# A change to a kernel

A Trainium2 kernel in raw Bass. Each change is traced through the code before it is run; then its result is given, and at the end why.

## The inputs

From the reference program:

~~~python
kernel_name = 'mk_xattn_ffn_d2_seqx_r4_66c015'
~~~

The reference program's inputs, by name, type and shape:

~~~text
x: float32 [2, 1024, 256]
ctx_768: float32 [2, 77, 192]
mask_BxS_bf1: bool [2, 1024]
mask_BxS2_bf1: bool [2, 77]
L0_xattn_Wq: float32 [256, 256]
L0_xattn_bq: float32 [256]
L0_xattn_Wkv: float32 [512, 192]
L0_xattn_bkv: float32 [512]
L0_xattn_Wo: float32 [256, 256]
L0_xattn_bo: float32 [256]
L0_ffn_Wg: float32 [8, 256]
L0_ffn_W1: float32 [8, 1024, 256]
L0_ffn_b1: float32 [8, 1024]
L0_ffn_Wo: float32 [256, 512]
L0_ffn_bo: float32 [256]
L1_xattn_Wq: float32 [256, 128]
L1_xattn_Wk: float32 [192, 128]
L1_xattn_Wv: float32 [192, 256]
L1_xattn_W_film_in: float32 [256, 512]
L1_xattn_b_film_in: float32 [512]
L1_xattn_W_film_out: float32 [256, 512]
L1_xattn_b_film_out: float32 [512]
L1_xattn_g_norm_in: float32 [256]
L1_xattn_b_norm_in: float32 [256]
L1_xattn_g_norm_out: float32 [256]
L1_xattn_b_norm_out: float32 [256]
L1_xattn_g_ffn: float32 [256]
L1_xattn_b_ffn: float32 [256]
L1_xattn_W1: float32 [256, 1024]
L1_xattn_b1: float32 [1024]
L1_xattn_W2: float32 [1024, 256]
L1_xattn_b2: float32 [256]
L1_xattn_log_dt: float32 [256]
L1_xattn_A_re: float32 [256, 64]
L1_xattn_A_im: float32 [256, 64]
L1_xattn_C_re: float32 [256, 64]
L1_xattn_C_im: float32 [256, 64]
L1_xattn_D_skip: float32 [256]
L1_xattn_mod_gate: float32 []
L1_ffn_w_gate: float32 [256, 8]
L1_ffn_w_expert: float32 [256, 256]
L1_ffn_b_expert: float32 [256]
~~~

## The kernel

This version passes the check below. Parts that the changes do not touch are left out, as marked.

~~~python
import math
from contextlib import ExitStack
import concourse.bass as bass
from concourse import mybir
P = 128
NB, L, D = 2, 1024, 256
NT, TB = NB * L // P, L // P
KD = D // P
BLK = 512
NBLK = NB * L // BLK
S2, DC = 77, 192
CC = DC // 2
H0, DH0 = 16, 16
HG = 8
GW = HG * S2
BW = GW // 2
NCH = 5
NE, HID0 = 8, 512
H1, DH1, TOPK = 4, 32, 32
SW = H1 * S2
NS = 64
R = 32
HID1 = 1024
CAP = 100.0
BIAS_ROW = 96
NSEL = 2
ST = (NSEL * NB * L + NE * (P - 1)) // P
FLOOR = -0.5 + 1.0 / 512
KCH, KPARTS = 4, 9
KW = 32
ARENA = 37360
BROWS = 2 * 32 + NE
HUGE = 1.0e30
TAKEN = -3.0e38
ROUND = 1.5 * 2.0 ** 23
EPS = 1e-5
# ... lines 37 to 40 left out
ALU = mybir.AluOpType
ACT = mybir.ActivationFunctionType
AX = mybir.AxisListType.X
ENGINES = ("sync", "scalar", "vector", "gpsimd", "tensor")
class Steps:
    def __init__(self, eng, sem):
        self.eng, self.sem, self.n = eng, sem, 0
    def done(self, ins):
        self.n += 1
        ins.then_inc(self.sem, 1)
    def settle(self):
        self.eng.wait_ge(self.sem, self.n)
def build(nc, d, out, last="F"):
    ctx = ExitStack()
    with ctx:
        def sb(name, shape, dt=F32):
            return ctx.enter_context(nc.sbuf_tensor(name, shape, dt))
        def sem(name):
            return ctx.enter_context(nc.semaphore(name))
        stages = "ABCDEF"[:"ABCDEF".index(last) + 1]
        ps = ctx.enter_context(nc.psum_tensor("ps", [P, 8, BLK], F32))
        X = sb("X", [P, NT, D])
        ident = sb("ident", [P, P])
# ... lines 64 to 69 left out
        sgn = sb("sgn", [P, 1])
# ... lines 71 to 85 left out
        mv = sb("mv", [P, 2 * TB, 2])
        rstd = sb("rstd", [P, 2 * TB])
        arena = sb("arena", [P, ARENA])
        class Region:
            def __init__(self, at=0):
                self.at = at
            def take(self, *dims):
                n = math.prod(dims)
                v = arena[:, self.at:self.at + n]
                self.at += n
                assert self.at <= ARENA, self.at
                names = "abcd"[:len(dims)]
                if len(dims) > 1:
                    kw = {c: k for c, k in zip(names, dims)}
                    v = v.rearrange(f"p ({' '.join(names)}) -> p {' '.join(names)}", **kw)
                return v
# ... lines 102 to 117 left out
        KT = rb.take(R, NS)
# ... lines 119 to 139 left out
        KS0r, KS0i, KSCr, KSCi = (rk.take(4, D) for _ in range(4))
        KS0n, KSCn = rk.take(D), rk.take(D)
        DF = rk.take(4, L)
# ... lines 143 to 147 left out
        rc = Region(keep_k)
        U, XIN = rc.take(NT, D), rc.take(NT, D)
        AT, VW = rc.take(NT * P), rc.take(NB, 2, 2 * D)
        keep_c = rc.at
        uT = rc.take(KD, L)
        wqk = rc.take(KD, NB, SW)
        kb1 = rc.take(NB, SW)
        vT1 = rc.take(KD, NB * S2)
        k1T = rc.take(NB * S2)
        maskb = rc.take(NB, SW)
        tmask = rc.take(NT)
        Sc, Rk, Ex = rc.take(2, SW), rc.take(2, SW), rc.take(2, SW)
        top = rc.take(2, H1, TOPK)
        smC = rc.take(2, 3, H1)
        a77 = rc.take(2, S2)
        xn = rc.take(2, D)
        KL = rc.take(L // P, D)
        rd = Region(keep_c)
        DI = rd.take(8, BLK)
        YF = rd.take(4, 4, D)
# ... lines 168 to 178 left out
        scr_z = nc.dram_tensor("scr_z", [NT * P, D], F32, kind="Internal").ap()
        scr_y = nc.dram_tensor("scr_y", [ST * P, D], F32, kind="Internal").ap()
        scr_k = nc.dram_tensor("scr_k", [L, D], F32, kind="Internal").ap()
        names = """x_in consts_in wA_in wB_in wC_in wE_in rows_in kparam_in dft_in
# ... lines 183 to 190 left out
            exC_in exC attn_ready AT_ps AT_sb film_ps xin_ready maskC vw_zero bfilm_in
# ... lines 192 to 197 left out
        def load(eng, dst, src, signal):
            eng.dma_start(dst, src).then_inc(s[signal], 16)
        def prow(name):
            return d[name].rearrange("(o d) -> o d", o=1).broadcast_to([P, D])
        def chunked(name, k):
            return d[name].rearrange("(k p) n -> p k n", k=k)
        block = ctx.enter_context(nc.Block())
        ends = {e: 0 for e in ENGINES}
        def stage_end(name, eng):
            ends[name] += 1
            eng.drain().then_inc(s["stage_end"], 1)
            eng.wait_ge(s["stage_end"], len(ENGINES) * ends[name])
        def ln_stats(v, own, src, n, at, signal, bs=0):
            for j in range(n):
                own.done(v.bn_stats(bstat[:, bs + j, :], src(j)))
            own.settle()
            for j in range(n):
                ins = v.bn_aggr(mv[:, at + j, :], bstat[:, bs + j, :])
            ins.then_inc(s[signal], 1)
        def ln_rstd(p, own, n, at, stats, count, signal):
            p.wait_ge(s[stats], count)
            own.done(p.tensor_scalar(rstd[:, at:at + n], mv[:, at:at + n, 1], EPS, None, ALU.add))
            own.settle()
            p.tensor_tensor(rstd[:, at:at + n], rstd[:, at:at + n], neghalf[:, 0:n], ALU.pow).then_inc(s[signal], 1)
        def normalise(v, dst, src, k):
            return v.tensor_scalar(dst, src, mv[:, k, 0:1], rstd[:, k:k + 1], ALU.subtract, ALU.mult)
        def chan(i, c):
            v = kp[:, i, :].rearrange("p (j c) -> p j c", j=2)[:, :, c * 16:(c + 1) * 16]
            return v.unsqueeze(3).broadcast_to([P, 2, 16, R])
        def bank(i, n=BLK):
            return ps[:, i, 0:n]
# ... lines 229 to 311 left out
        def _(pe):
            def mm(o, l, r, first, final):
                return pe.matmul(o, l, r, start=first, stop=final)
# ... lines 315 to 332 left out
            for b in range(NB):
# ... lines 334 to 352 left out
                NU = 2 * TB
# ... lines 354 to 410 left out
                def turn_x(u):
                    pe.wait_ge(s[f"gx{u % 2}"], 16 * (u // 2 + 1))
                    if u:
                        pe.wait_ge(s["xTg_sb"], u)
                    for k in range(KD):
                        ins = pe.transpose(ps[:, 6, k * P:(k + 1) * P],
                                           xg[:, u % 2, k * P:(k + 1) * P], ident[:])
                    ins.then_inc(s["xTg_ps"], 1)
# ... lines 419 to 466 left out
            if "C" in stages:
# ... lines 468 to 488 left out
                for b in range(NB):
                    for t in range(TB):
                        n = b * TB + t
                        pe.wait_ge(s["u_ready"], n + 1)
                        if n >= 2:
                            pe.wait_ge(s["uT_sb"], n - 1)
                        for k in range(KD):
                            ins = pe.transpose(ps[:, n % 2, k * P:(k + 1) * P], U[:, n, k * P:(k + 1) * P], ident[:])
                        ins.then_inc(s["uT_ps"], 1)
                    for step in range(TB + 1):
                        if step < TB:
                            n, t = b * TB + step, step
                            pe.wait_ge(s["uT_sb"], n + 1)
                            if n >= 2:
                                pe.wait_ge(s["sC_read"], n - 1)
                            for k in range(KD):
                                ins = mm(bank(2 + n % 2, SW), uT[:, k, t * P:(t + 1) * P], wqk[:, k, b, :], k == 0, k == KD - 1)
                            ins.then_inc(s["sC_ps"], 1)
                        if step >= 1:
                            n = b * TB + step - 1
                            pe.wait_ge(s["attn_ready"], n + 1)
                            if n:
                                pe.wait_ge(s["AT_sb"], n)
                            pe.transpose(ps[0:S2, 4, 0:P], a77[:, n % 2, :], ident[:]).then_inc(s["AT_ps"], 1)
                            pe.wait_ge(s["AT_sb"], n + 1)
                            if n >= 2:
                                pe.wait_ge(s["xin_ready"], n - 1)
                            mm(bank(6 + n % 2), AT[0:BIAS_ROW + 1, n * P:(n + 1) * P], VW[0:BIAS_ROW + 1, b, 0, :], True, True)\
                                .then_inc(s["film_ps"], 1)
                            if b == 0:
                                m = step - 1
                                if m == 0:
                                    pe.wait_ge(s["k_in"], 16)
                                    pe.wait_ge(s["dft_in"], 16)
                                else:
                                    pe.wait_ge(s["ks_done"], m)
                                for k in range(4):
                                    ins = mm(bank(5), DF[:, k, m * P:(m + 1) * P],
                                             KL.rearrange("p (j k) n -> p j k n", j=2)[:, :, k, :], k == 0, k == 3)
                                ins.then_inc(s["ks_ps"], 1)
# ... lines 529 to 560 left out
                def turn_E(i):
                    for t in range(4):
                        n = i * 4 + t
                        pe.wait_ge(s["zE_ready"], n + 1)
                        if n >= 2:
                            pe.wait_ge(s["xTE_sb"], n - 1)
                        for k in range(KD):
                            ins = pe.transpose(ps[:, n % 2, k * P:(k + 1) * P], xnE[:, t, k * P:(k + 1) * P], ident[:])
                        ins.then_inc(s["xTE_ps"], 1)
# ... lines 570 to 617 left out
        def _(a):
            own = Steps(a, s["own_a"])
            def copy(o, i):
                return a.activation(o, i, ACT.Copy)
# ... lines 622 to 633 left out
            for b in range(NB):
# ... lines 635 to 645 left out
                NU = 2 * TB
# ... lines 647 to 661 left out
            if "B" in stages:
# ... lines 663 to 675 left out
                own.done(a.activation(kp[:, 11, :], kp[:, 9, :], ACT.Sin, scale=-two_pi, bias=halfpi[:]))
                a.activation(kp[:, 12, :], kp[:, 7, :], ACT.Sin, scale=math.pi).then_inc(s["kp_exp"], 1)
                a.wait_ge(s["lgB_exp0"], 1)
                a.activation(rt[1], rt[0], ACT.Exp).then_inc(s["lgB_exp"], 1)
                def put_x(u):
                    a.wait_ge(s["xTg_ps"], u + 1)
                    if u >= 2:
                        a.wait_ge(s["h_ps"], u - 1)
                    copy(xTg[:, u % 2, :, :].rearrange("p k c -> p (k c)"), ps[:, 6, 0:D])\
                        .then_inc(s["xTg_sb"], 1)
                put_x(0)
                for st in range(ST + 2):
# ... lines 688 to 695 left out
                    if 0 <= st - 1 < ST:
                        u = st - 1
                        a.wait_ge(s["gT_ps"], u + 1)
                        if u >= 2:
                            a.wait_ge(s["yB_ps"], u - 1)
                        copy(gT[:, u % 2, :, :].rearrange("p f c -> p (f c)"), bank(4)).then_inc(s["gT_sb"], 1)
                    c, part = st // KPARTS, st % KPARTS
                    if 1 <= c <= KCH and part < 2:
# ... lines 704 to 713 left out
                    if c < KCH and part == 3:
                        a.wait_ge(s["kv_arg"], 2 * c + 2)
                        for mag in (Pr, Qr):
                            a.activation(mag, mag, ACT.Exp).then_inc(s["mag_ready"], 1)
                stage_end("scalar", a)
            if "C" in stages:
                a.wait_ge(s["prepC_ps"], 1)
                copy(k1T[:, :], bank(0, NB * S2)).then_inc(s["prepC_sb"], 1)
                for g in range(2):
                    a.wait_ge(s["prepC_ps"], 2 + g)
                    copy(vT1[:, g, :], bank(1 + g, NB * S2)).then_inc(s["prepC_sb"], 1)
                for b in range(NB):
                    for g in range(2):
                        a.wait_ge(s["prepC_ps"], 4 + 2 * b + g)
                        copy(wqk[:, g, b, :], bank(4 + 2 * b + g, SW)).then_inc(s["prepC_sb"], 1)
                for b in range(NB):
                    for t in range(TB):
                        n = b * TB + t
                        a.wait_ge(s["uT_ps"], n + 1)
                        if b and t == 0:
                            a.wait_ge(s["sC_ps"], TB)
                        copy(uT[:, :, t * P:(t + 1) * P], ps[:, n % 2, 0:D].rearrange("p (k c) -> p k c", k=KD))\
                            .then_inc(s["uT_sb"], 1)
                    for t in range(TB):
                        n = b * TB + t
                        a.wait_ge(s["exC_in"], n + 1)
                        a.activation(Ex[:, n % 2, :], Ex[:, n % 2, :], ACT.Exp).then_inc(s["exC"], 1)
                        a.wait_ge(s["AT_ps"], n + 1)
                        if n == 0:
                            a.wait_ge(s["maskC"], 1)
                        copy(AT[0:S2, n * P:(n + 1) * P], ps[0:S2, 4, 0:P]).then_inc(s["AT_sb"], 1)
                        if b == 0:
                            a.wait_ge(s["ks_ps"], t + 1)
                            copy((KS0r, KS0i)[t // 4][:, t % 4, :], ps[:, 5, 0:D]).then_inc(s["ks_sb"], 1)
                stage_end("scalar", a)
            if "D" in stages:
                for n in range(NB * 4):
                    a.wait_ge(s["xf_ps"], n + 1)
                    if n:
                        a.wait_ge(s["yf_ready"], n)
                    copy(XS, ps[:, 0:4, 0:D]).then_inc(s["xf_sb"], 1)
                stage_end("scalar", a)
            if "E" in stages:
                def put_xT(i):
                    for t in range(4):
                        a.wait_ge(s["xTE_ps"], i * 4 + t + 1)
                        if t == 0 and i:
                            a.wait_ge(s["hE_ps"], 8 * i)
                        copy(xT[:, :, t * P:(t + 1) * P], ps[:, t % 2, 0:D].rearrange("p (k c) -> p k c", k=KD))\
                            .then_inc(s["xTE_sb"], 1)
                def put_zTF(i):
                    for t in range(4):
                        a.wait_ge(s["zTF_ps"], i * 4 + t + 1)
                        if t == 0 and i:
                            a.wait_ge(s["yF_ps"], 4 * i)
                        copy(zTF[:, :, t * P:(t + 1) * P], ps[:, 6, 0:D].rearrange("p (k c) -> p k c", k=KD))\
                            .then_inc(s["zTF_sb"], 1)
                put_xT(0)
                for i in range(NBLK):
                    for f in range(HID1 // P):
# ... lines 774 to 777 left out
                        if f == 0 and i:
                            a.wait_ge(s["oE_ps"], 4 * i)
                        a.activation(hT[:, f, :], bank(2 + n % 2), ACT.Gelu, bias=b1p[:, f:f + 1]).then_inc(s["hE_sb"], 1)
                    if i + 1 < NBLK:
                        put_xT(i + 1)
                    if i and "F" in stages:
                        put_zTF(i - 1)
            if "F" in stages:
                put_zTF(NBLK - 1)
                a.wait_ge(s["lgF"], 1)
                a.activation(fs[:, 1], fs[:, 0], ACT.Exp).then_inc(s["lgF_exp"], 1)
        @block.gpsimd
        def _(p):
            own = Steps(p, s["own_p"])
            def add_oE(n):
                p.wait_ge(s["oE_ready"], n + 1)
                p.wait_ge(s["xbE"], n + 1)
                p.tensor_tensor(X[:, n, :], X[:, n, :], oE[:, n % 2, :], ALU.add).then_inc(s["xE_done"], 1)
# ... lines 796 to 800 left out
            for b in range(NB):
                ln_rstd(p, own, TB, 0, "lnA_stats", b + 1, "lnA_rstd")
                p.wait_ge(s["zA_ready"], (b + 1) * TB)
                for t in range(TB):
                    T = b * TB + t
# ... lines 806 to 841 left out
            if "C" in stages:
                own.done(p.memset(AT[:, :], 0.0))
                own.settle()
                p.memset(AT[BIAS_ROW:BIAS_ROW + 1, :], 1.0).then_inc(s["maskC"], 1)
                p.wait_ge(s["maskC"], 1)
                for b in range(NB):
                    ln_rstd(p, own, TB, 0, "lnC_stats", b + 1, "lnC_rstd")
                    ln_rstd(p, own, TB, TB, "lnU_stats", b + 1, "lnU_rstd")
                stage_end("gpsimd", p)
            if "D" in stages:
                for b in range(NB):
                    for m in range(4):
# ... lines 854 to 857 left out
                        kn = KS0n if m == 0 else KS0r[:, m, :]
                        p.tensor_tensor(pt_[:, 0, :], XS[:, 2, :], KS0r[:, m, :], ALU.mult).then_inc(s["pr_p"], 1)
                        p.tensor_tensor(pt_[:, 1, :], XS[:, 3, :], KS0i[:, m, :], ALU.mult).then_inc(s["pr_p"], 1)
                        p.tensor_tensor(pt_[:, 2, :], XS[:, 2, :], KS0i[:, m, :], ALU.mult).then_inc(s["pr_p"], 1)
                        p.tensor_tensor(pt_[:, 3, :], XS[:, 3, :], kn, ALU.mult).then_inc(s["pr_p"], 1)
                    p.wait_ge(s["xf_ps"], 4 * b + 4)
                    for t in range(TB):
                        T = b * TB + t
                        p.tensor_tensor(XIN[:, T, :], XIN[:, T, :], rows[:, DSKIP, :], ALU.mult).then_inc(s["xskip"], 1)
                stage_end("gpsimd", p)
            if "E" in stages:
# ... lines 869 to 886 left out
        def _(v):
            own = Steps(v, s["own_v"])
            def tt(o, x, y, op):
                own.done(v.tensor_tensor(o, x, y, op))
            def ts(o, x, c1, c2, op0, op1=ALU.bypass):
                own.done(v.tensor_scalar(o, x, c1, c2, op0, op1) if c2 is not None else v.tensor_scalar(o, x, c1, None, op0))
            def stt(o, x, c, y, op0, op1):
                return v.scalar_tensor_tensor(out=o, in0=x, scalar=c, in1=y, op0=op0, op1=op1)
            def bc(x, n):
                return x.unsqueeze(2).broadcast_to([x.shape[0], x.shape[1], n])
            def earlier_tiles(a, b, totals):
                own.done(v.memset(a, 0.0))
                own.settle()
                own.done(v.tensor_copy(a[:, 1:NT, :], totals[:, 0:NT - 1, :]))
                own.settle()
                shift = 1
                while shift < NT:
                    own.done(v.tensor_copy(b[:, 0:shift, :], a[:, 0:shift, :]))
                    tt(b[:, shift:NT, :], a[:, shift:NT, :], a[:, 0:NT - shift, :], ALU.add)
                    own.settle()
                    a, b, shift = b, a, 2 * shift
                return a
# ... lines 909 to 917 left out
            for b in range(NB):
# ... lines 919 to 924 left out
                NU = 2 * TB
                for step in range(NU + 4):
# ... lines 927 to 943 left out
                    if step >= 4 and step % 2 == 1:
                        T = b * TB + (step - 5) // 2
# ... lines 946 to 949 left out
            if "B" in stages:
# ... lines 951 to 970 left out
                ARE, AIM, CRE, CIM, LOGDT, DT, AR, TURN, TH, ABS, SIN, COS, SINH = range(13)
                q = lambda i: kp[:, i, :]
                def op(o, x, y, kind):
                    tt(q(o), q(x), q(y), kind)
                    own.settle()
                def turns(o, r, x):
                    ts(r, x, ROUND, -ROUND, ALU.add, ALU.add)
                    own.settle()
                    tt(o, x, r, ALU.subtract)
                    own.settle()
# ... lines 981 to 1025 left out
                def red(o, x, kind):
                    own.done(v.tensor_reduce(o, x, AX, kind))
                    own.settle()
                def tts(o, x, y, kind):
                    tt(o, x, y, kind)
                    own.settle()
                def recip(o, x):
                    own.done(v.reciprocal(o, x))
                    own.settle()
# ... lines 1035 to 1107 left out
                def turns4(o, r):
                    ts(r, o, ROUND, -ROUND, ALU.add, ALU.add)
                    own.settle()
                    tt(o, o, r, ALU.subtract)
                    own.settle()
                    return stt(r, o, -1.0, o, ALU.mult, ALU.max)
                def quads(x):
                    return x.rearrange("p (j c k) -> p j c k", j=2, k=R)
                def flat(x):
                    return x.rearrange("p c k -> p (c k)")
# ... lines 1118 to 1158 left out
                for T in range(NT):
                    v.wait_ge(s[f"gy{T % 2}"], 32 * (T // 2 + 1))
                    own.done(stt(X[:, T, :], yg[:, T % 2, 0, :], cw[:, 0, T:T + 1], X[:, T, :], ALU.mult, ALU.add))
                    own.settle()
                    stt(X[:, T, :], yg[:, T % 2, 1, :], cw[:, 1, T:T + 1], X[:, T, :], ALU.mult, ALU.add).then_inc(s["xB_done"], 1)
                stage_end("vector", v)
            if "C" in stages:
                v.wait_ge(s["wC_in"], 16 * 6)
                v.memset(VW[:], 0.0).then_inc(s["vw_zero"], 1)
                for b in range(NB):
                    ts(maskb[:, b, :].rearrange("p (h k) -> p h k", h=H1),
# ... lines 1170 to 1172 left out
                for b in range(NB):
                    v.tensor_tensor(kb1[:, b, :].rearrange("p (h k) -> p h k", h=H1),
                                    k1T[:, b * S2:(b + 1) * S2].unsqueeze(1).broadcast_to([P, H1, S2]),
                                    bc(mask32[:], S2), ALU.mult).then_inc(s["prepC_v"], 1)
                v.wait_ge(s["bfilm_in"], 16 * NB)
                for b in range(NB):
                    for io in range(2):
# ... lines 1180 to 1195 left out
                for b in range(NB):
                    ln_stats(v, own, lambda j: X[:, b * TB + j, :], TB, 0, "lnC_stats")
                    v.wait_ge(s["lnC_rstd"], b + 1)
                    for t in range(TB):
                        normalise(v, U[:, b * TB + t, :], X[:, b * TB + t, :], t).then_inc(s["u_ready"], 1)
                    v.wait_ge(s["u_ready"], (b + 1) * TB)
                    ln_stats(v, own, lambda j: U[:, b * TB + j, :], TB, TB, "lnU_stats")
                    v.wait_ge(s["lnU_rstd"], b + 1)
                    for step in range(TB + 1):
                        if step < TB:
                            n, par = b * TB + step, step % 2
                            S, Rr, E = Sc[:, par, :], Rk[:, par, :], Ex[:, par, :]
                            hv = lambda x: x.rearrange("p (h k) -> p h k", h=H1)
                            v.wait_ge(s["sC_ps"], n + 1)
                            stt(S, bank(2 + n % 2, SW), 1.0 / math.sqrt(DH1), maskb[:, b, :], ALU.mult, ALU.add)\
                                .then_inc(s["sC_read"], 1)
                            v.wait_ge(s["sC_read"], n + 1)
                            for r in range(TOPK // 8):
                                cur = S if r == 0 else Rr
                                for h in range(H1):
                                    own.done(v.max(top[:, par, h, 8 * r:8 * r + 8], hv(cur)[:, h, :]))
                                own.settle()
                                if r == 0:
                                    v.tensor_tensor(hv(E), hv(S), bc(top[:, par, :, 0], S2), ALU.subtract)\
                                        .then_inc(s["exC_in"], 1)
                                for h in range(H1):
                                    own.done(v.match_replace(hv(Rr)[:, h, :], top[:, par, h, 8 * r:8 * r + 8],
                                                             hv(cur)[:, h, :], TAKEN))
                                own.settle()
                            v.wait_ge(s["exC"], n + 1)
                            own.done(stt(E, Rr, TAKEN / 1.5, E, ALU.is_le, ALU.mult))
                            own.settle()
                            own.done(v.tensor_reduce(smC[:, par, 0, :], hv(E), AX, ALU.add))
                            own.settle()
                            own.done(v.reciprocal(smC[:, par, 1, :], smC[:, par, 0, :]))
                            own.settle()
                            ts(smC[:, par, 2, :], smC[:, par, 1, :], tmask[:, n:n + 1], None, ALU.mult)
                            own.settle()
                            tt(hv(E), hv(E), bc(smC[:, par, 2, :], S2), ALU.mult)
                            own.settle()
                            if n >= 2:
                                v.wait_ge(s["AT_ps"], n - 1)
                            v.tensor_reduce(a77[:, par, :], E.rearrange("p (h k) -> p k h", h=H1), AX, ALU.add)\
                                .then_inc(s["attn_ready"], 1)
                        if step >= 1:
                            n = b * TB + step - 1
                            par = n % 2
                            if b == 0:
                                m = step - 1
                                v.wait_ge(s["ks_sb"], m + 1)
                                stt((KSCr, KSCi)[m // 4][:, m % 4, :], (KS0r, KS0i)[m // 4][:, m % 4, :], sgn[:, 0:1],
                                    ps[:, 5, D:2 * D], ALU.mult, ALU.add).then_inc(s["ks_done"], 1)
                            own.done(normalise(v, xn[:, par, :], U[:, n, :], TB + step - 1))
                            own.settle()
                            v.wait_ge(s["film_ps"], n + 1)
                            tt(xn[:, par, :], xn[:, par, :], ps[:, 6 + n % 2, 0:D], ALU.mult)
                            own.settle()
                            v.tensor_tensor(XIN[:, n, :], xn[:, par, :], ps[:, 6 + n % 2, D:2 * D], ALU.add)\
                                .then_inc(s["xin_ready"], 1)
# ... lines 1255 to 1261 left out
            if "D" in stages:
                for b in range(NB):
                    for m in range(4):
# ... lines 1265 to 1268 left out
                        Y, T = (lambda r: YF[:, m, r, :]), (lambda r: tmpD[:, r, :])
# ... lines 1270 to 1283 left out
                    for t in range(TB):
                        n = b * TB + t
                        T = tmpD[:, 4 + n % 2, :]
# ... lines 1287 to 1296 left out
            if "E" in stages:
                v.wait_ge(s["b1p_ps"], 1)
                v.tensor_tensor(b1p, ps[:, 7, 0:HID1 // P], b1[:], ALU.add).then_inc(s["b1p_sb"], 1)
                ts(w1[:, 0, :], w1[:, 0, :], gb_ffn[:, 0, 0:1], None, ALU.mult)
                v.tensor_scalar(w1[:, 1, :], w1[:, 1, :], gb_ffn[:, 0, 1:2], None, ALU.mult).then_inc(s["w1s"], 1)
                def front_E(i):
                    ln_stats(v, own, lambda j: U[:, 4 * i + j, :], 4, 0, "lnE_stats")
                    v.wait_ge(s["lnE_rstd"], i + 1)
                    if i:
                        v.wait_ge(s["xTE_ps"], 4 * i)
                    for t in range(4):
                        normalise(v, xnE[:, t, :], U[:, 4 * i + t, :], t).then_inc(s["zE_ready"], 1)
                    for t in range(4):
                        own.done(v.tensor_tensor(U[:, 4 * i + t, :], U[:, 4 * i + t, :], rows[:, B2, :], ALU.add))
                    own.settle()
                def add_E(n):
                    v.wait_ge(s["oE_ps"], n + 1)
                    v.tensor_tensor(U[:, n, :], U[:, n, :], ps[:, 4 + n % 2, 0:D], ALU.add).then_inc(s["oE_read"], 1)
                    v.wait_ge(s["oE_read"], n + 1)
                    ln_stats(v, own, lambda j: U[:, n, :], 1, 8 + n % 2, "lnO_stats", bs=TB + n % 2)
                def norm_E(n):
                    v.wait_ge(s["lnO_rstd"], n + 1)
                    if n >= 2:
                        v.wait_ge(s["xE_done"], n - 1)
                    own.done(normalise(v, oE[:, n % 2, :], U[:, n, :], 8 + n % 2))
                    own.settle()
                    v.tensor_tensor(oE[:, n % 2, :], oE[:, n % 2, :], rows[:, GNO, :], ALU.mult).then_inc(s["oE_ready"], 1)
                def front_F(i):
                    v.wait_ge(s["xE_done"], 4 * i + 4)
                    ln_stats(v, own, lambda j: X[:, 4 * i + j, :], 4, 4, "lnF_stats", bs=4)
                    v.wait_ge(s["lnF_rstd"], i + 1)
                    if i:
                        v.wait_ge(s["zTF_ps"], 4 * i)
                    for t in range(4):
                        normalise(v, zF[:, t, :], X[:, 4 * i + t, :], 4 + t).then_inc(s["zF_ready"], 1)
                def back_F(i):
                    for t in range(4):
                        n = 4 * i + t
                        v.wait_ge(s["yF_ps"], n + 1)
                        tt(yF[:, n, :], ps[:, 7, 0:D], rows[:, BEXP, :], ALU.add)
                        v.tensor_copy(lg[:, n, :], ps[:, 7, D:D + NE]).then_inc(s["yF_sb"], 1)
# ... lines 1338 to 1381 left out
def host_inputs(inp):
    import numpy as np
    A = {k: np.ascontiguousarray(np.asarray(x)) for k, x in inp.items()}
# ... lines 1385 to 1392 left out
    o["c_desc8"] = np.tile(np.arange(NE, 0, -1, dtype=np.float32), (P, 4))
    o["c_ramps"] = np.tile(np.concatenate([R * np.arange(R), np.arange(R)]).astype(np.float32), (P, 1))
    N = L
# ... lines 1396 to 1406 left out
    def columns(*v):
        return np.concatenate([x.reshape(-1, P) for x in v]).T
# ... lines 1409 to 1415 left out
    o["c_iota"] = np.tile(np.arange(P, dtype=np.float32), (P, 1))
# ... lines 1417 to 1432 left out
def kernel(**inputs):
    import concourse.bacc as bacc
    from concourse.bass_utils import run_bass_kernel_spmd
    nc = bacc.Bacc("TRN2", target_bir_lowering=False, num_devices=1)
    arrays = host_inputs(inputs)
    d = {k: nc.dram_tensor(f"in_{k}", a.shape, mybir.dt.from_np(a.dtype), kind="ExternalInput").ap()
         for k, a in arrays.items()}
    out = nc.dram_tensor("out", (NB, L, D), F32, kind="ExternalOutput").ap()
    build(nc, d, out)
    r = run_bass_kernel_spmd(nc, [{f"in_{k}": a for k, a in arrays.items()}], core_ids=[0])
    return r.results[0]["out"]
~~~

## The check

Each version is built for the chip and then run in the instruction-level simulator with its race detector on. The run must end, and the outputs must be finite and agree with the reference within bounds. A version can fail by a data race, a semaphore race, a deadlock, NaN or inf, wrong values, a read of memory that it has not written, or a refusal by the build. The simulator fills memory that was never written with NaN and refuses most reads of bytes that still belong to an earlier tile.

## Change 1, to the kernel above

~~~diff
--- before.py
+++ after.py
@@ -28,7 +28,7 @@
 FLOOR = -0.5 + 1.0 / 512
 KCH, KPARTS = 4, 9
 KW = 32
-ARENA = 37360
+ARENA = 37328
 BROWS = 2 * 32 + NE
 HUGE = 1.0e30
 TAKEN = -3.0e38
@@ -83,8 +83,8 @@
         mgate = sb("mgate", [P, 1])
         tmask8, vmask8 = sb("tmask8", [P, NT], U8), sb("vmask8", [P, NB, S2], U8)
         bstat = sb("bstat", [P, TB + 2, 6])
-        mv = sb("mv", [P, 2 * TB, 2])
-        rstd = sb("rstd", [P, 2 * TB])
+        mv = sb("mv", [P, 3 * TB, 2])
+        rstd = sb("rstd", [P, 3 * TB])
         arena = sb("arena", [P, ARENA])
         class Region:
             def __init__(self, at=0):
@@ -149,17 +149,17 @@
         U, XIN = rc.take(NT, D), rc.take(NT, D)
         AT, VW = rc.take(NT * P), rc.take(NB, 2, 2 * D)
         keep_c = rc.at
-        uT = rc.take(KD, L)
+        uT = rc.take(2, KD, P)
         wqk = rc.take(KD, NB, SW)
+        filmS = Region(rc.at).take(2, 2 * D)
         kb1 = rc.take(NB, SW)
         vT1 = rc.take(KD, NB * S2)
         k1T = rc.take(NB * S2)
         maskb = rc.take(NB, SW)
         tmask = rc.take(NT)
         Sc, Rk, Ex = rc.take(2, SW), rc.take(2, SW), rc.take(2, SW)
-        top = rc.take(2, H1, TOPK)
-        smC = rc.take(2, 3, H1)
-        a77 = rc.take(2, S2)
+        top, topx = rc.take(2, H1, TOPK), rc.take(2, H1, TOPK)
+        smC = rc.take(2, 4, H1)
         xn = rc.take(2, D)
         KL = rc.take(L // P, D)
         rd = Region(keep_c)
@@ -188,7 +188,7 @@
             gx0 gx1 xTg_ps xTg_sb h_ps sig_ready g_ready gT_ps gT_sb yB_ps yB_ready ys0 ys1 gy0 gy1 xB_done
             kp_exp kp_par kv_arg mag_ready k_trig k_sin k_used k_ps k_sb k_out k_in w2_in wfilm_in ks_ps ks_sb ks_done
             lnC_stats lnC_rstd u_ready uT_ps uT_sb lnU_stats lnU_rstd prepC_ps prepC_sb prepC_v sC_ps sC_read
-            exC_in exC attn_ready AT_ps AT_sb film_ps xin_ready maskC vw_zero bfilm_in
+            top_neg top_full exC ex_sum rec_ready weighted xn_ready film_sb attn_ready AT_ps AT_sb film_ps xin_ready maskC vw_zero bfilm_in
             dfi_in xf_ps xf_sb xf_read pr_p pr_v yf_ready yd_ps xskip xt_ready
             lnE_stats lnE_rstd zE_ready xTE_ps xTE_sb b1p_ps b1p_sb w1s hE_ps hE_sb oE_ps oE_read
             lnO_stats lnO_rstd oE_ready xbE xE_done
@@ -486,46 +486,52 @@
                             ins = mm(ps[0:S2, 2 * b + io, :], vT1[:, g, b * S2:(b + 1) * S2], wfilm[:, g, io, :], g == 0, g == 1)
                         ins.then_inc(s["prepC_ps"], 1)
                 pe.wait_ge(s["prepC_v"], 6)
-                for b in range(NB):
-                    for t in range(TB):
-                        n = b * TB + t
-                        pe.wait_ge(s["u_ready"], n + 1)
+                def turn_u(n):
+                    pe.wait_ge(s["u_ready"], n + 1)
+                    if n >= 2:
+                        pe.wait_ge(s["uT_sb"], n - 1)
+                    for k in range(KD):
+                        ins = pe.transpose(ps[:, n % 2, k * P:(k + 1) * P], U[:, n, k * P:(k + 1) * P], ident[:])
+                    ins.then_inc(s["uT_ps"], 1)
+                def scores(n):
+                    pe.wait_ge(s["uT_sb"], n + 1)
+                    if n >= 2:
+                        pe.wait_ge(s["sC_read"], n - 1)
+                    for k in range(KD):
+                        ins = mm(bank(2 + n % 2, SW), uT[:, n % 2, k, :], wqk[:, k, n // TB, :], k == 0, k == KD - 1)
+                    ins.then_inc(s["sC_ps"], 1)
+                turn_u(0)
+                turn_u(1)
+                scores(0)
+                for step in range(NT + 1):
+                    if step + 2 < NT:
+                        turn_u(step + 2)
+                    if step + 1 < NT:
+                        scores(step + 1)
+                    if 1 <= step <= 8:
+                        m = step - 1
+                        if m == 0:
+                            pe.wait_ge(s["k_in"], 16)
+                            pe.wait_ge(s["dft_in"], 16)
+                        else:
+                            pe.wait_ge(s["ks_done"], m)
+                        for k in range(4):
+                            ins = mm(bank(5), DF[:, k, m * P:(m + 1) * P],
+                                     KL.rearrange("p (j k) n -> p j k n", j=2)[:, :, k, :], k == 0, k == 3)
+                        ins.then_inc(s["ks_ps"], 1)
+                    if step >= 1:
+                        n = step - 1
+                        pe.wait_ge(s["attn_ready"], n + 1)
+                        if n:
+                            pe.wait_ge(s["AT_sb"], n)
+                        for h in range(H1):
+                            ins = mm(ps[0:S2, 4, 0:P], Ex[:, n % 2, h * S2:(h + 1) * S2], ident[:], h == 0, h == H1 - 1)
+                        ins.then_inc(s["AT_ps"], 1)
+                        pe.wait_ge(s["AT_sb"], n + 1)
                         if n >= 2:
-                            pe.wait_ge(s["uT_sb"], n - 1)
-                        for k in range(KD):
-                            ins = pe.transpose(ps[:, n % 2, k * P:(k + 1) * P], U[:, n, k * P:(k + 1) * P], ident[:])
-                        ins.then_inc(s["uT_ps"], 1)
-                    for step in range(TB + 1):
-                        if step < TB:
-                            n, t = b * TB + step, step
-                            pe.wait_ge(s["uT_sb"], n + 1)
-                            if n >= 2:
-                                pe.wait_ge(s["sC_read"], n - 1)
-                            for k in range(KD):
-                                ins = mm(bank(2 + n % 2, SW), uT[:, k, t * P:(t + 1) * P], wqk[:, k, b, :], k == 0, k == KD - 1)
-                            ins.then_inc(s["sC_ps"], 1)
-                        if step >= 1:
-                            n = b * TB + step - 1
-                            pe.wait_ge(s["attn_ready"], n + 1)
-                            if n:
-                                pe.wait_ge(s["AT_sb"], n)
-                            pe.transpose(ps[0:S2, 4, 0:P], a77[:, n % 2, :], ident[:]).then_inc(s["AT_ps"], 1)
-                            pe.wait_ge(s["AT_sb"], n + 1)
-                            if n >= 2:
-                                pe.wait_ge(s["xin_ready"], n - 1)
-                            mm(bank(6 + n % 2), AT[0:BIAS_ROW + 1, n * P:(n + 1) * P], VW[0:BIAS_ROW + 1, b, 0, :], True, True)\
-                                .then_inc(s["film_ps"], 1)
-                            if b == 0:
-                                m = step - 1
-                                if m == 0:
-                                    pe.wait_ge(s["k_in"], 16)
-                                    pe.wait_ge(s["dft_in"], 16)
-                                else:
-                                    pe.wait_ge(s["ks_done"], m)
-                                for k in range(4):
-                                    ins = mm(bank(5), DF[:, k, m * P:(m + 1) * P],
-                                             KL.rearrange("p (j k) n -> p j k n", j=2)[:, :, k, :], k == 0, k == 3)
-                                ins.then_inc(s["ks_ps"], 1)
+                            pe.wait_ge(s["film_sb"], n - 1)
+                        mm(bank(6 + n % 2), AT[0:BIAS_ROW + 1, n * P:(n + 1) * P], VW[0:BIAS_ROW + 1, n // TB, 0, :], True, True)\
+                            .then_inc(s["film_ps"], 1)
                 stage_end("tensor", pe)
             if "D" in stages:
                 for b in range(NB):
@@ -726,25 +732,42 @@
                     for g in range(2):
                         a.wait_ge(s["prepC_ps"], 4 + 2 * b + g)
                         copy(wqk[:, g, b, :], bank(4 + 2 * b + g, SW)).then_inc(s["prepC_sb"], 1)
-                for b in range(NB):
-                    for t in range(TB):
-                        n = b * TB + t
-                        a.wait_ge(s["uT_ps"], n + 1)
-                        if b and t == 0:
-                            a.wait_ge(s["sC_ps"], TB)
-                        copy(uT[:, :, t * P:(t + 1) * P], ps[:, n % 2, 0:D].rearrange("p (k c) -> p k c", k=KD))\
-                            .then_inc(s["uT_sb"], 1)
-                    for t in range(TB):
-                        n = b * TB + t
-                        a.wait_ge(s["exC_in"], n + 1)
-                        a.activation(Ex[:, n % 2, :], Ex[:, n % 2, :], ACT.Exp).then_inc(s["exC"], 1)
-                        a.wait_ge(s["AT_ps"], n + 1)
-                        if n == 0:
-                            a.wait_ge(s["maskC"], 1)
-                        copy(AT[0:S2, n * P:(n + 1) * P], ps[0:S2, 4, 0:P]).then_inc(s["AT_sb"], 1)
-                        if b == 0:
-                            a.wait_ge(s["ks_ps"], t + 1)
-                            copy((KS0r, KS0i)[t // 4][:, t % 4, :], ps[:, 5, 0:D]).then_inc(s["ks_sb"], 1)
+                def put_uT(n):
+                    a.wait_ge(s["uT_ps"], n + 1)
+                    if n >= 2:
+                        a.wait_ge(s["sC_ps"], n - 1)
+                    copy(uT[:, n % 2, :, :].rearrange("p k c -> p (k c)"), ps[:, n % 2, 0:D]).then_inc(s["uT_sb"], 1)
+                put_uT(0)
+                put_uT(1)
+                for n in range(NT + 1):
+                    if n < NT:
+                        a.wait_ge(s["top_neg"], n + 1)
+                        if n >= 2:
+                            a.wait_ge(s["AT_ps"], n - 1)
+                        for h in range(H1):
+                            a.activation(Ex[:, n % 2, h * S2:(h + 1) * S2], Sc[:, n % 2, h * S2:(h + 1) * S2], ACT.Exp,
+                                         bias=smC[:, n % 2, 3, h:h + 1]).then_inc(s["exC"], 1)
+                        if n + 2 < NT:
+                            put_uT(n + 2)
+                        a.wait_ge(s["top_full"], n + 1)
+                        if n >= 2:
+                            a.wait_ge(s["ex_sum"], 4 * (n - 1))
+                        for h in range(H1):
+                            a.activation(topx[:, n % 2, h, :], top[:, n % 2, h, :], ACT.Exp, bias=smC[:, n % 2, 3, h:h + 1],
+                                         accum_out=smC[:, n % 2, 0, h:h + 1]).then_inc(s["ex_sum"], 1)
+                    if n:
+                        T = n - 1
+                        if T < TB:
+                            a.wait_ge(s["ks_ps"], T + 1)
+                            copy((KS0r, KS0i)[T // 4][:, T % 4, :], ps[:, 5, 0:D]).then_inc(s["ks_sb"], 1)
+                        a.wait_ge(s["AT_ps"], T + 1)
+                        if T == 0:
+                            a.wait_ge(s["maskC"], 2)
+                        copy(AT[0:S2, T * P:(T + 1) * P], ps[0:S2, 4, 0:P]).then_inc(s["AT_sb"], 1)
+                        a.wait_ge(s["film_ps"], T + 1)
+                        if T >= 2:
+                            a.wait_ge(s["xin_ready"], T - 1)
+                        copy(filmS[:, T % 2, :], bank(6 + T % 2)).then_inc(s["film_sb"], 1)
                 stage_end("scalar", a)
             if "D" in stages:
                 for n in range(NB * 4):
@@ -840,13 +863,37 @@
                             .then_inc(s[f"gy{T % 2}"], 16)
                 stage_end("gpsimd", p)
             if "C" in stages:
-                own.done(p.memset(AT[:, :], 0.0))
-                own.settle()
+                p.memset(AT[:, :], 0.0).then_inc(s["maskC"], 1)
+                p.wait_ge(s["maskC"], 1)
                 p.memset(AT[BIAS_ROW:BIAS_ROW + 1, :], 1.0).then_inc(s["maskC"], 1)
-                p.wait_ge(s["maskC"], 1)
-                for b in range(NB):
+                p.wait_ge(s["maskC"], 2)
+                def rstd_u(b):
                     ln_rstd(p, own, TB, 0, "lnC_stats", b + 1, "lnC_rstd")
-                    ln_rstd(p, own, TB, TB, "lnU_stats", b + 1, "lnU_rstd")
+                    ln_rstd(p, own, TB, TB * (b + 1), "lnU_stats", b + 1, "lnU_rstd")
+                    p.wait_ge(s["lnU_rstd"], b + 1)
+                rstd_u(0)
+                for step in range(1, NT + 2):
+                    if step >= 2:
+                        n = step - 2
+                        p.wait_ge(s["film_sb"], n + 1)
+                        p.wait_ge(s["xn_ready"], n + 1)
+                        own.done(p.tensor_tensor(xn[:, n % 2, :], xn[:, n % 2, :], filmS[:, n % 2, 0:D], ALU.mult))
+                        own.settle()
+                        p.tensor_tensor(XIN[:, n, :], xn[:, n % 2, :], filmS[:, n % 2, D:2 * D], ALU.add)\
+                            .then_inc(s["xin_ready"], 1)
+                    if step == 3:
+                        rstd_u(1)
+                    if step <= NT:
+                        n = step - 1
+                        hE = Ex[:, n % 2, :].rearrange("p (h k) -> p h k", h=H1)
+                        p.wait_ge(s["rec_ready"], n + 1)
+                        p.wait_ge(s["exC"], 4 * (n + 1))
+                        p.tensor_tensor(hE, hE, smC[:, n % 2, 2, :].unsqueeze(2).broadcast_to([P, H1, S2]), ALU.mult)\
+                            .then_inc(s["weighted"], 1)
+                        if n >= 2:
+                            p.wait_ge(s["xin_ready"], n - 1)
+                        p.tensor_scalar(xn[:, n % 2, :], U[:, n, :], mv[:, TB + n, 0:1], rstd[:, TB + n:TB + n + 1],
+                                        ALU.subtract, ALU.mult).then_inc(s["xn_ready"], 1)
                 stage_end("gpsimd", p)
             if "D" in stages:
                 for b in range(NB):
@@ -1193,65 +1240,63 @@
                             tt(sc, sc, rows[r97, GNI, :], ALU.mult)
                             own.settle()
                         v.nop().then_inc(s["prepC_v"], 1)
-                for b in range(NB):
+                def front_u(b):
                     ln_stats(v, own, lambda j: X[:, b * TB + j, :], TB, 0, "lnC_stats")
                     v.wait_ge(s["lnC_rstd"], b + 1)
                     for t in range(TB):
                         normalise(v, U[:, b * TB + t, :], X[:, b * TB + t, :], t).then_inc(s["u_ready"], 1)
                     v.wait_ge(s["u_ready"], (b + 1) * TB)
-                    ln_stats(v, own, lambda j: U[:, b * TB + j, :], TB, TB, "lnU_stats")
-                    v.wait_ge(s["lnU_rstd"], b + 1)
-                    for step in range(TB + 1):
-                        if step < TB:
-                            n, par = b * TB + step, step % 2
-                            S, Rr, E = Sc[:, par, :], Rk[:, par, :], Ex[:, par, :]
-                            hv = lambda x: x.rearrange("p (h k) -> p h k", h=H1)
-                            v.wait_ge(s["sC_ps"], n + 1)
-                            stt(S, bank(2 + n % 2, SW), 1.0 / math.sqrt(DH1), maskb[:, b, :], ALU.mult, ALU.add)\
-                                .then_inc(s["sC_read"], 1)
-                            v.wait_ge(s["sC_read"], n + 1)
-                            for r in range(TOPK // 8):
-                                cur = S if r == 0 else Rr
-                                for h in range(H1):
-                                    own.done(v.max(top[:, par, h, 8 * r:8 * r + 8], hv(cur)[:, h, :]))
-                                own.settle()
-                                if r == 0:
-                                    v.tensor_tensor(hv(E), hv(S), bc(top[:, par, :, 0], S2), ALU.subtract)\
-                                        .then_inc(s["exC_in"], 1)
-                                for h in range(H1):
-                                    own.done(v.match_replace(hv(Rr)[:, h, :], top[:, par, h, 8 * r:8 * r + 8],
-                                                             hv(cur)[:, h, :], TAKEN))
-                                own.settle()
-                            v.wait_ge(s["exC"], n + 1)
-                            own.done(stt(E, Rr, TAKEN / 1.5, E, ALU.is_le, ALU.mult))
+                    ln_stats(v, own, lambda j: U[:, b * TB + j, :], TB, TB * (b + 1), "lnU_stats")
+                    v.wait_ge(s["lnU_stats"], b + 1)
+                hv = lambda x: x.rearrange("p (h k) -> p h k", h=H1)
+                front_u(0)
+                for step in range(NT + 1):
+                    if step == 3:
+                        front_u(1)
+                    n, par = step, step % 2
+                    S, Rr = Sc[:, par, :], Rk[:, par, :]
+                    if n < NT:
+                        v.wait_ge(s["sC_ps"], n + 1)
+                        if n >= 2:
+                            v.wait_ge(s["exC"], 4 * (n - 1))
+                        stt(S, bank(2 + n % 2, SW), 1.0 / math.sqrt(DH1), maskb[:, n // TB, :], ALU.mult, ALU.add)\
+                            .then_inc(s["sC_read"], 1)
+                        v.wait_ge(s["sC_read"], n + 1)
+                    for r in range(TOPK // 8):
+                        if n < NT:
+                            cur = S if r == 0 else Rr
+                            for h in range(H1):
+                                ins = v.max(top[:, par, h, 8 * r:8 * r + 8], hv(cur)[:, h, :])
+                                if r == 3 and h == H1 - 1:
+                                    ins.then_inc(s["top_full"], 1)
+                                    v.wait_ge(s["top_full"], n + 1)
+                                else:
+                                    own.done(ins)
                             own.settle()
-                            own.done(v.tensor_reduce(smC[:, par, 0, :], hv(E), AX, ALU.add))
+                            if r == 0:
+                                v.tensor_scalar(smC[:, par, 3, :], top[:, par, :, 0], -1.0, None, ALU.mult)\
+                                    .then_inc(s["top_neg"], 1)
+                            for h in range(H1):
+                                own.done(v.match_replace(hv(Rr)[:, h, :], top[:, par, h, 8 * r:8 * r + 8],
+                                                         hv(cur)[:, h, :], TAKEN))
                             own.settle()
-                            own.done(v.reciprocal(smC[:, par, 1, :], smC[:, par, 0, :]))
+                        if r == 0 and n:
+                            q_ = smC[:, 1 - par]
+                            v.wait_ge(s["ex_sum"], 4 * n)
+                            own.done(v.reciprocal(q_[:, 1, :], q_[:, 0, :]))
                             own.settle()
-                            ts(smC[:, par, 2, :], smC[:, par, 1, :], tmask[:, n:n + 1], None, ALU.mult)
-                            own.settle()
-                            tt(hv(E), hv(E), bc(smC[:, par, 2, :], S2), ALU.mult)
-                            own.settle()
-                            if n >= 2:
-                                v.wait_ge(s["AT_ps"], n - 1)
-                            v.tensor_reduce(a77[:, par, :], E.rearrange("p (h k) -> p k h", h=H1), AX, ALU.add)\
-                                .then_inc(s["attn_ready"], 1)
-                        if step >= 1:
-                            n = b * TB + step - 1
-                            par = n % 2
-                            if b == 0:
-                                m = step - 1
-                                v.wait_ge(s["ks_sb"], m + 1)
-                                stt((KSCr, KSCi)[m // 4][:, m % 4, :], (KS0r, KS0i)[m // 4][:, m % 4, :], sgn[:, 0:1],
-                                    ps[:, 5, D:2 * D], ALU.mult, ALU.add).then_inc(s["ks_done"], 1)
-                            own.done(normalise(v, xn[:, par, :], U[:, n, :], TB + step - 1))
-                            own.settle()
-                            v.wait_ge(s["film_ps"], n + 1)
-                            tt(xn[:, par, :], xn[:, par, :], ps[:, 6 + n % 2, 0:D], ALU.mult)
-                            own.settle()
-                            v.tensor_tensor(XIN[:, n, :], xn[:, par, :], ps[:, 6 + n % 2, D:2 * D], ALU.add)\
-                                .then_inc(s["xin_ready"], 1)
+                            v.tensor_scalar(q_[:, 2, :], q_[:, 1, :], tmask[:, n - 1:n], None, ALU.mult)\
+                                .then_inc(s["rec_ready"], 1)
+                    if n:
+                        E = Ex[:, 1 - par, :]
+                        v.wait_ge(s["weighted"], n)
+                        stt(E, Rk[:, 1 - par, :], TAKEN / 1.5, E, ALU.is_le, ALU.mult).then_inc(s["attn_ready"], 1)
+                    if 1 <= step <= 8:
+                        m = step - 1
+                        v.wait_ge(s["ks_sb"], m + 1)
+                        stt((KSCr, KSCi)[m // 4][:, m % 4, :], (KS0r, KS0i)[m // 4][:, m % 4, :], sgn[:, 0:1],
+                            ps[:, 5, D:2 * D], ALU.mult, ALU.add).then_inc(s["ks_done"], 1)
+                v.wait_ge(s["ks_done"], 8)
                 for re, im, ny in ((KS0r, KS0i, KS0n), (KSCr, KSCi, KSCn)):
                     own.done(v.tensor_copy(ny, re[:, 0, :]))
                     own.settle()
~~~

### Trace

**Step 1. The hunks in order.**
- `ARENA` falls from 37360 to 37328 floats.
- `mv` goes to `[P, 24, 2]` and `rstd` to `[P, 24]`.
- The stage C map: `uT` becomes 2 slots of `[KD, P]`, `filmS` is laid over whatever follows `wqk`, `topx` is new, `smC` gets a fourth row, `a77` goes.
- Names: `exC_in` goes; `top_neg top_full ex_sum rec_ready weighted xn_ready film_sb` come.
- PE: one loop over 17 steps. Transposes use banks 0/1, scores 2/3, AT 4 (now four accumulating matmuls), ks 5, film 6/7.
- Scalar: exponentials per head with bias, `accum_out` sums, copies of uT, KS, AT and film.
- Pool: `maskC` counts to 2; the softmax weight, `xn` and `XIN` move here.
- Vector: top-k, reciprocal, selection and the KS combination remain.

**Step 2. Space.** `mv` and `rstd` grow by 16 + 8 = 24 floats and the arena shrinks by 32, so the total does not grow. Stage C changes by -1536 (`uT`) + 256 (`topx`) + 8 (`smC`) - 154 (`a77`) = -1426 floats. The extents of the other regions are in left-out lines, so whether one of them exceeds 37328 cannot be formed here. The load into `KL`, whose address moves, is also left out; PE still waits for `k_in`.

**Step 3. Does `filmS` cover live data?** It needs 2·512 = 1024 floats. After `wqk` come `kb1` 616, `vT1` 308 and `k1T` 154, 1078 in all, so `maskb` is untouched. Vector reads `k1T` before its first two `prepC_v` increments, and PE holds `pe.wait_ge(s["prepC_v"], 6)`. PE's own reads of `kb1` and `vT1` precede its film matmul, and matmuls complete in program order. Scalar writes `filmS` only after `film_ps`. The old bytes are dead.

**Step 4. Front of stage C.** `front_u(0)` puts lnC in `mv` 0..7 and lnU in 8..15; `front_u(1)` puts lnU in 16..23. Pool reads `mv[:, TB + n]`, 8..23, inside 24. `rstd_u` waits for `lnU_stats` and then `lnU_rstd`, which covers both operands and, through vector's `u_ready` wait, `U`. Is `mv` 0..7 overwritten too early by the second front? Pool's read precedes `lnC_rstd`, which vector waited on. `rstd` 0..7 is rewritten only after `lnC_stats` 2, behind vector's `u_ready` 8. `bstat` reuse stands behind `lnU_stats`.

**Step 5. uT and scores.** `put_uT(n)` waits `sC_ps` n-1, so scores n-2 have read the slot. `turn_u(n)` waits `uT_sb` n-1, so the bank was copied. `scores(n)` waits `uT_sb` n+1 and `sC_read` n-1. For n = 2: 1, 1, 3, 1. For n = 8, `U[8]` is needed at PE step 6, while vector makes it at step 3.

**Step 6. Scores and top values in two slots.** At step n vector rewrites `Sc` after `exC` 4(n-1), which is all heads of tile n-2. `top` and `smC` row 3 have scalar's `topx` as a reader; vector waited `ex_sum` 4(n-1) at step n-1, covering tile n-2. Row 0 is rewritten by scalar after `top_full` n+1; vector settled its reciprocal of tile n-2 at step n-1. Row 2 is read by Pool before `weighted`, which vector waits on each step. `Rk` was last read by the selection of step n-1; the settled maxima of step n lie behind it in the same vector FIFO before `match_replace` writes.

The last `max` goes to `top_full` instead of `own_v`, but vector waits for it before the final replacement. Every top value is therefore complete for that reader.

**Step 7. Ex through four engines.** Scalar writes after `top_neg` n+1 and `AT_ps` n-1; Pool waits `rec_ready` n+1 and `exC` 4(n+1); vector waits `weighted`; PE waits `attn_ready` n+1. Each link covers the whole tile. For n = 15: 16, 14; 16, 64; 16; 16.

**Step 8. Are the values the same?** Exp(S + (-max)) equals the former expression. The denominator sums exp over the 32 kept values per head; formerly it summed the same 32 selected entries. `match_replace` takes one entry per top value, so ties keep the count. Fully masked rows still give exp(0). Weighting before selecting commutes. The head sum moves into four matmuls with `ident`: lhsT `[128, 77]`, output `[77, 128]`, start only at h = 0, no other open group in bank 4. The Trainium skill says a first matmul clears bits over its bank and quadrants and later ones accumulate, which is the sum wanted. The bias and `accum_out` are `[P, 1]` float32; the skill gives ScalarE both.

**Step 9. Film and XIN.** Scalar copies bank 6 + T%2 after `film_ps`; PE reuses it after `film_sb` n-1. `filmS` slot T%2 waits `xin_ready` T-1. Pool reads only SBUF, which matters because the skill denies GpSimd any PSUM access. `xn` is rewritten after `xin_ready` n-1, and the product settles before the add. `AT` is zeroed, then row 96 set, then scalar waits `maskC` 2.

**Step 10. Can the engines lock?** Step 0: vector needs scores(0), issued before PE's loop; it sends `top_neg` 1 and `top_full` 1. Scalar does Ex(0), `put_uT(2)` after PE's `turn_u(2)`, then the sums.

Step 1: vector needs scores(1), from PE step 0, then `ex_sum` 4, sends `rec_ready` 1, and gets `weighted` 1 from Pool step 1. It then awaits `ks_sb` 1; scalar reaches that after `top_full` 2, already sent, and PE issues the ks matmul before `attn_ready`.

Step 3 is the suspicious one: vector enters `front_u(1)` and waits for Pool, which first needs `film_sb` 2. That comes from PE step 2 with `attn_ready` 2, sent in vector step 2; scalar's iteration 2 needs `top_neg` 3, `top_full` 3 and `ks_ps` 2, with PE needing `ks_done` 1. All precede. Pool then answers `lnC_rstd` 2, and vector does not wait for `lnU_rstd`.

A middle trip, vector step 9: `weighted` 9 needs Pool past `film_sb` 8, hence `attn_ready` 8 from vector step 8. Last: vector step 16 skips the top-k, waits `ex_sum` 64 and `weighted` 16; PE and scalar finish tile 15; Pool step 17 writes `XIN[15]`. No cycle appears.

**Step 11. KS and bank 5.** Scalar copies, vector reads after `ks_sb` m+1, PE rewrites after `ks_done` m. Eight trips at steps 1..8, and vector's `ks_done` 8 wait precedes the Nyquist copies. No two engines meet in the bank.

**Step 12. Weighing.** No fault was found. The riskiest new access is scalar's write into `filmS` over `kb1`, `vT1` and `k1T`, closed by `pe.wait_ge(s["prepC_v"], 6)` ahead of `film_ps`. What remains uncertain is the unseen extent of the other regions against 37328 and the unseen loads. The forecast is a pass.

Verdict before the run: it passes the check (chance of passing: 82 in 100).

### Result

The version passed the check.

## Why change 1 passed

A near version failed with a data race:

~~~text
RaceCondition: Single-core race (core 0)
READ(rstd) without proper synchronization with prior op WRITE(rstd) which is Pool instruction #149, but this READ is only synchronized with Pool instructions through #148.
Prior Instruction I-6653 :  PL TensorTensor wait:S[own_p]>=9 out=[dt.float32@rstd_set+8:[[24, 128], [1, 8]]] in=[dt.float32@rstd_set+8:[[24, 128], [1, 8]], dt.float32@neghalf_set:[[8, 128], [1, 8]]] op=AluOpType.pow  update:S[lnU_rstd]++1
[cut]
~~~

From that version to this one:

~~~diff
--- before.py
+++ after.py
@@ -871,4 +871,5 @@
                     ln_rstd(p, own, TB, 0, "lnC_stats", b + 1, "lnC_rstd")
                     ln_rstd(p, own, TB, TB * (b + 1), "lnU_stats", b + 1, "lnU_rstd")
+                    p.wait_ge(s["lnU_rstd"], b + 1)
                 rstd_u(0)
                 for step in range(1, NT + 2):
~~~

The change moves the normalisation of `xn` from vector to Pool. Pool then both writes `rstd` (the `pow` in `ln_rstd`) and reads it as `rstd[:, TB + n:TB + n + 1]`.

In the earlier kernel the reader was vector, and `v.wait_ge(s["lnU_rstd"], b + 1)` protected it. That wait is gone. Inside `ln_rstd`, `own.settle()` stands after the `EPS` add and before the `pow`, so it does not cover the `pow`, which increments `s[signal]`. So `p.wait_ge(s["lnU_rstd"], b + 1)` in `rstd_u` is what orders the read.

The near version lacks exactly that line. Its message names a `READ(rstd)` synchronised with Pool only through #148, while the write is #149: the `pow` into eight floats from `rstd_set+8`, updating `lnU_rstd`. Those are columns 8 to 15, batch 0. The reading instruction is cut from the message; it is likely the first `xn` `tensor_scalar`.

The deciding rule comes from the message, with the reader taken from the code: a Pool read needs a wait that covers the earlier Pool write, or an explicit drain between them, and program order is not accepted. The Trainium skill's page on the GPSIMD engine states the hazard for partitions that a different core wrote; here both operands start at partition 0. Whether a chip would read stale values was not run.

The trace in hindsight. The forecast was right. Step 4 decided it: "`rstd_u` waits for `lnU_stats` and then `lnU_rstd`, which covers both operands" names the `lnU_rstd` wait that the near version lacks. Step 12, however, ranked the `filmS` overlay as the riskiest access, not this Pool read of Pool's own `rstd`.

The recounts hold: 24 floats of growth against 32 saved, -1426 in stage C, 1078 against 1024 for `filmS`, and the wait values at n = 2 and n = 15.

Step 2 left open the unseen regions against 37328 and the unseen load into `KL`. The pass settles both for the build and the simulator.

To carry over. When a change moves a read to the engine that also produces the value, and drops the old reader's wait, check that a wait that covers the last write, or an explicit drain, stands before the new read. A `settle()` that stands before that write does not cover it.
